# A change to a kernel

A Trainium2 kernel in raw Bass. Each change is traced through the code before it is run; then its result is given, and at the end why.

## The inputs

From the reference program:

~~~python
kernel_name = 'mk_adj_resnorm_d1_adj_r2_a086b0'
_drawn_inputs = setup_inputs
def setup_inputs(seed: int=0):
    np.random.seed(seed)
    _w = jnp.asarray
    def _rec_inputs():
        import jax
        import jax.numpy as jnp
        _gk = jax.random.key(seed)
        x = -0.0005963 + 1.001 * jax.random.normal(jax.random.fold_in(_gk, 1), (2048, 256), jnp.float32)
        _a = jax.random.bernoulli(jax.random.fold_in(_gk, 2), 0.00195312, (2048, 2048))
        _a = jnp.logical_or(_a, jnp.swapaxes(_a, -1, -2))
        _a = jnp.logical_or(_a, jnp.eye(2048, dtype=bool))
        _af = _a.astype(jnp.float32)
        adj = _af
        return (x, adj)
    x, adj = _rec_inputs()
    def _L0_gnn_setup():
        import jax, jax.numpy as jnp
        import numpy as np
        N = 3072
        D_IN = 256
        D_OUT = 256
        DENSITY = 0.005
        key = jax.random.key(seed)
        ks = jax.random.split(key, 12)
        x = jax.random.normal(ks[0], (N, D_IN), dtype=jnp.float32)
        adj_a = (jax.random.uniform(ks[1], (N, N)) < DENSITY).astype(jnp.float32)
        adj_b = (jax.random.uniform(ks[2], (N, N)) < DENSITY).astype(jnp.float32)
        W_sa = jax.random.normal(ks[3], (D_IN, D_OUT), dtype=jnp.float32) * (1.414 / np.sqrt(D_IN + D_OUT))
        a_sa = jax.random.normal(ks[4], (1, 2 * D_OUT), dtype=jnp.float32) * (1.414 / np.sqrt(1 + 2 * D_OUT))
        stdv = 1.0 / np.sqrt(D_OUT)
        W_gcnb = jax.random.uniform(ks[5], (D_IN, D_OUT), minval=-stdv, maxval=stdv, dtype=jnp.float32)
        b_gcnb = jax.random.uniform(ks[6], (D_OUT,), minval=-stdv, maxval=stdv, dtype=jnp.float32)
        s = 1.0 / np.sqrt(2 * D_IN)
        Wa = jax.random.uniform(ks[7], (1, 2 * D_IN), minval=-s, maxval=s, dtype=jnp.float32)
        ba = jax.random.uniform(ks[8], (1,), minval=-s, maxval=s, dtype=jnp.float32)
        Wb = jax.random.uniform(ks[9], (1, 2 * D_IN), minval=-s, maxval=s, dtype=jnp.float32)
        bb = jax.random.uniform(ks[10], (1,), minval=-s, maxval=s, dtype=jnp.float32)
        return {'x': x, 'adj_a': adj_a, 'adj_b': adj_b, 'W_sa': W_sa, 'a_sa': a_sa, 'W_gcnb': W_gcnb, 'b_gcnb': b_gcnb, 'Wa': Wa, 'ba': ba, 'Wb': Wb, 'bb': bb}
    _L0_gnn_all = _L0_gnn_setup()
    _L0_gnn_in = {k: v for k, v in _L0_gnn_all.items() if k in ('W_sa', 'a_sa', 'W_gcnb', 'b_gcnb', 'Wa', 'ba', 'Wb', 'bb')}
    del _L0_gnn_all
    return {'x': x, 'adj': adj, 'L0_gnn_W_sa': _L0_gnn_in['W_sa'], 'L0_gnn_a_sa': _L0_gnn_in['a_sa'], 'L0_gnn_W_gcnb': _L0_gnn_in['W_gcnb'], 'L0_gnn_b_gcnb': _L0_gnn_in['b_gcnb'], 'L0_gnn_Wa': _L0_gnn_in['Wa'], 'L0_gnn_ba': _L0_gnn_in['ba'], 'L0_gnn_Wb': _L0_gnn_in['Wb'], 'L0_gnn_bb': _L0_gnn_in['bb']}
def setup_inputs(seed=0):
    import zlib
    import numpy as np
    out = dict(_drawn_inputs(seed))
    spreads = {}
    factors = {'L0_gnn_a_sa': 2.97, 'L0_gnn_b_gcnb': 8.0, 'L0_gnn_Wa': 2.918}
    for name, (base, spread) in spreads.items():
        noise = np.random.default_rng([zlib.crc32(name.encode()), seed]).standard_normal(out[name].shape)
        drawn = base * np.exp(spread * noise) if base else spread * noise
        out[name] = jnp.asarray(drawn.astype(out[name].dtype))
    for name, factor in factors.items():
        out[name] = (out[name] * factor).astype(out[name].dtype)
    return out
~~~

## The kernel

This version passes the check below. Parts that the changes do not touch are left out, as marked.

~~~python
from contextlib import ExitStack
import concourse.bass as bass
from concourse import mybir
P = 128
ALU = mybir.AluOpType
ACT = mybir.ActivationFunctionType
F32 = mybir.dt.float32
F32R = mybir.dt.float32r
SLOPE = 0.01
EPS_ATTN = 1e-5
EPS_NORM = 1e-5
def gnn_layer(nc, x, adj, W_sa, a_sa, W_gcnb, b_gcnb, Wa, ba, Wb, bb, out):
    N, D = x.shape
    TILES = N // P
    KC = D // P
    QB = 4
    QPT = TILES // QB
    QUADS = TILES * QPT
    GT = 2
    QPG = GT * QPT
    GROUPS = TILES // GT
    BODY_TILES = 2 * GT
    BODY = BODY_TILES * QPT
    TURNS = TILES // BODY_TILES
    LOOK = 4
    PRO = 4
    PRO_TURNS = TILES // PRO
    XR = 2
    C_LR = D
    C_G = D + 2
    C_NBR = C_G + D
    C_OWN = C_NBR + 2
    WC = C_OWN + 2
    HN = D + 2
    GN = D + 2
    with ExitStack() as ctx:
        def sb(name, shape, dt=F32):
            return ctx.enter_context(nc.sbuf_tensor(name, shape, dt))
        def psum(name):
            return ctx.enter_context(nc.psum_tensor(name, [P, 512], F32))
        def sem(name):
            return ctx.enter_context(nc.semaphore(name))
        ident = sb("ident", [P, P])
        ident_r = sb("ident_r", [P, P], F32R)
        w_raw = sb("w_raw", [P, KC, WC])
        w_hi = sb("w_hi", [P, KC, WC], F32R)
        w_lo = sb("w_lo", [P, KC, WC], F32R)
# ... lines 48 to 52 left out
        x_in = sb("x_in", [P, XR, 2, D])
        xT_hi = sb("xT_hi", [P, PRO, D], F32R)
        xT_lo = sb("xT_lo", [P, PRO, D], F32R)
        score_99 = sb("score_99", [P, TILES, 2])
        own_logit = sb("own_logit", [P, TILES, 2])
        node_scale = sb("node_scale", [P, TILES, 1])
        row_eps = sb("row_eps", [P, TILES])
        sl_row = sb("sl_row", [P, N])
        h_hi = sb("h_hi", [P, TILES, HN], F32R)
        h_lo = sb("h_lo", [P, TILES, HN], F32R)
        y_hi = sb("y_hi", [P, TILES, GN], F32R)
        y_lo = sb("y_lo", [P, TILES, GN], F32R)
        adj_in = sb("adj_in", [P, 2, N], F32R)
        expo = sb("expo", [P, 2, TILES, GT * P])
        adjT = sb("adjT", [P, 4, QB * P], F32R)
        e_full = sb("e_full", [P, 2, QB * P])
# ... lines 69 to 77 left out
        tr = [psum(f"tr{i}") for i in range(4)]
        acc_e = [psum(f"acc_e{i}") for i in range(2)]
        acc_g = [psum(f"acc_g{i}") for i in range(2)]
# ... lines 81 to 84 left out
        biases_in = sem("biases_in")
        x_loaded = [sem(f"x_loaded{i}") for i in range(XR)]
        adj_loaded = [sem(f"adj_loaded{i}") for i in range(2)]
        xres_loaded = [sem(f"xres_loaded{i}") for i in range(2)]
        stored = [sem(f"stored{i}") for i in range(BODY_TILES)]
        ident_zero = sem("ident_zero")
        ident_ready = sem("ident_ready")
        ident_r_ready = sem("ident_r_ready")
        zeros_ready = sem("zeros_ready")
        gate_cols_tr = sem("gate_cols_tr")
        score_w = sem("score_w")
# ... lines 96 to 109 left out
        h_lo_ready = sem("h_lo_ready")
# ... lines 111 to 115 left out
        sl_row_ready = sem("sl_row_ready")
        cols_ready = sem("cols_ready")
        row_scale_exp = sem("row_scale_exp")
        expo_arg = sem("expo_arg")
        expo_ready = sem("expo_ready")
        adj_tr = sem("adj_tr")
        adjT_ready = sem("adjT_ready")
        e_ready = sem("e_ready")
        e_hi_ready = sem("e_hi_ready")
# ... lines 125 to 149 left out
        adj_rows = adj.rearrange("(t p) j -> t p j", p=P)
        out_rows = out.rearrange("(t p) d -> t p d", p=P)
        LOADED = 16
        BIASES = 3 * LOADED
        sl_banks = [tr[1], acc_e[1], acc_g[1], acc_e[1]]
        block = ctx.enter_context(nc.Block())
        def exists(it, n):
            return not isinstance(it, int) or BODY * it + n < QUADS
        def has_node_tile(it, s):
            return not isinstance(it, int) or PRO * it + s < TILES
        def run_node_tiles(eng, node_tile):
            for s in range(2):
                node_tile(0, s)
            with eng.Fori(0, PRO_TURNS - 1) as it:
                for s in range(2, 2 + PRO):
                    node_tile(it, s)
        def run_steps(eng, step, head_step):
            for n in range(QPG):
                head_step(n)
            with eng.Fori(0, TURNS - 1) as it:
                for n in range(QPG, QPG + BODY):
                    step(it, n)
            for n in range(QPG, BODY):
                step(TURNS - 1, n)
        @block.sync
        def _(sp):
            nc.sync.dma_start(x_in[:, 0], x_pairs[0]).then_inc(x_loaded[0], 16)
            nc.sync.dma_start(w_raw[:, :, 0:D], W_sa.rearrange("(k p) d -> p k d", p=P)).then_inc(w_sa_in, 16)
            nc.sync.dma_start(a_bcast[:], a_sa[0].partition_broadcast(P)).then_inc(a_in, 16)
            nc.sync.dma_start(w_raw[:, :, C_G:C_G + D],
                              W_gcnb.rearrange("(k p) d -> p k d", p=P)).then_inc(w_gcnb_in, 16)
            nc.sync.dma_start(gate_rows[0:2 * KC, :],
                              Wa.rearrange("o (c p) -> (o c) p", p=P)).then_inc(gate_rows_in, 16)
            nc.sync.dma_start(gate_rows[2 * KC:4 * KC, :],
                              Wb.rearrange("o (c p) -> (o c) p", p=P)).then_inc(gate_rows_in, 16)
            for s in range(1, XR):
                nc.sync.dma_start(x_in[:, s], x_pairs[s]).then_inc(x_loaded[s], 16)
            with sp.Fori(1, TILES // 2 // XR) as it:
                for s in range(XR):
                    sp.wait_ge(xT_tr, 2 * XR * it + 2 * s + 2 - 2 * XR)
                    nc.sync.dma_start(x_in[:, s], x_pairs[XR * it + s]).then_inc(x_loaded[s], 16)
            nc.sync.dma_start(bias_row[:], b_gcnb.partition_broadcast(P)).then_inc(biases_in, 16)
            nc.sync.dma_start(gate_bias[:, 0:1], ba.partition_broadcast(P)).then_inc(biases_in, 16)
            nc.sync.dma_start(gate_bias[:, 1:2], bb.partition_broadcast(P)).then_inc(biases_in, 16)
            for s in range(2):
                nc.sync.dma_start(x_res[:, s], x_rows[s]).then_inc(xres_loaded[s], 16)
            def store_row(t, s):
                sp.wait_ge(out_ready, t + 1)
                nc.sync.dma_start(out_rows[t], row[:, s]).then_inc(stored[s], 16)
            def load_x_res(t, s):
                nc.sync.dma_start(x_res[:, s % 2], x_rows[t]).then_inc(xres_loaded[s % 2], 16)
            with sp.Fori(0, TURNS - 1) as it:
                for s in range(BODY_TILES):
                    store_row(BODY_TILES * it + s, s)
                    load_x_res(BODY_TILES * it + s + 2, s)
            for s in range(BODY_TILES):
                store_row(TILES - BODY_TILES + s, s)
                if s < BODY_TILES - 2:
                    load_x_res(TILES - BODY_TILES + s + 2, s)
            for s in range(BODY_TILES):
                sp.wait_ge(stored[s], LOADED * TURNS)
        @block.gpsimd
        def _(pool):
            nc.gpsimd.memset(ident[:], 0.0).then_inc(ident_zero, 1)
            pool.wait_ge(ident_zero, 1)
            nc.gpsimd.affine_select(out=ident[:], in_=ident[:], compare_op=ALU.not_equal, fill=1.0, base=0,
                                    pattern=[[-1, P]], channel_multiplier=1).then_inc(ident_ready, 1)
            nc.gpsimd.memset(h_hi[:, :, D + 1:D + 2].bitcast(F32), 0.0).then_inc(zeros_ready, 1)
            nc.gpsimd.memset(h_lo[:, :, D + 1:D + 2].bitcast(F32), 0.0).then_inc(zeros_ready, 1)
            nc.gpsimd.memset(norm_consts[:, 0:1], EPS_NORM).then_inc(norm_consts_ready, 1)
            nc.gpsimd.memset(norm_consts[:, 1:2], -0.5).then_inc(norm_consts_ready, 1)
            pool.wait_ge(norm_consts_ready, 2)
            def load_adj(t, s):
                nc.gpsimd.dma_start(adj_in[:, s], adj_rows[t]).then_inc(adj_loaded[s], 16)
            def reload_adj(t, s):
                pool.wait_ge(adj_tr, QPT * t + QPT)
                load_adj(t + 2, s)
            def deviation(t, slot):
                pool.wait_ge(mom_ready, t + 1)
                nc.gpsimd.tensor_tensor(rstd[:, slot], moments[:, slot, 1:2], norm_consts[:, 0:1],
                                        ALU.add).then_inc(var_ready, 1)
                pool.wait_ge(var_ready, t + 1)
                nc.gpsimd.tensor_tensor(rstd[:, slot], rstd[:, slot], norm_consts[:, 1:2],
                                        ALU.pow).then_inc(rstd_ready, 1)
            def normalise(t, s):
                slot = s % 2
                deviation(t, slot)
                pool.wait_ge(rstd_ready, t + 1)
                pool.sem_inc(rstd_seen, 1)
                nc.gpsimd.tensor_scalar(row[:, s], row[:, s], moments[:, slot, 0:1], rstd[:, slot],
                                        ALU.subtract, ALU.mult).then_inc(out_ready, 1)
            pool.wait_ge(w_gcnb_hi, 1)
            nc.gpsimd.tensor_tensor(w_lo[:, :, C_G:C_G + D], w_raw[:, :, C_G:C_G + D],
                                    w_hi[:, :, C_G:C_G + D].bitcast(F32), ALU.subtract).then_inc(w_gcnb_lo, 1)
            pool.wait_ge(x_loaded[0], 2 * LOADED)
            load_adj(0, 0)
            pool.wait_ge(x_loaded[1], 2 * LOADED)
            load_adj(1, 1)
            for s in range(2):
                reload_adj(s, s)
            with pool.Fori(0, TURNS - 1) as it:
                for s in range(BODY_TILES):
                    reload_adj(BODY_TILES * it + s + 2, s % 2)
                    normalise(BODY_TILES * it + s, s)
            for s in range(BODY_TILES - 1):
                normalise(TILES - BODY_TILES + s, s)
            deviation(TILES - 1, (TILES - 1) % 2)
        @block.tensor
        def _(pe):
# ... lines 259 to 267 left out
            def project(it, s):
                pe.wait_ge(xT_hi_ready, PRO * it + s + 1)
                pe.wait_ge(xT_lo_ready, PRO * it + s + 1)
                first_use = isinstance(it, int) and PRO * it + s < 2
                for ps, lo_col, cols, bank_used, done in (
                        (acc_e[s % 2], 0, C_G, h_lo_ready, proj_e_done),
                        (acc_g[s % 2], C_G, WC - C_G, y_lo_ready, proj_g_done)):
                    if not first_use:
                        pe.wait_ge(bank_used, PRO * it + s - 1)
                    if first_use and s == 0 and ps is acc_e[0]:
                        for part in (w_sa_hi, w_sa_lo, score_w_lo):
                            pe.wait_ge(part, 1)
                    if first_use and s == 0 and ps is acc_g[0]:
                        for part in (w_gcnb_hi, w_gcnb_lo, gate_w_lo):
                            pe.wait_ge(part, 1)
                    terms = [(xt, w, k) for k in range(KC) for xt, w in ((xT_hi, w_hi), (xT_hi, w_lo), (xT_lo, w_hi))]
                    for n, (xt, w, k) in enumerate(terms):
                        last = nc.tensor.matmul(ps[:, 0:cols], xt[:, s % PRO, k * P:(k + 1) * P],
                                                w[:, k, lo_col:lo_col + cols],
                                                start=(n == 0), stop=(n == len(terms) - 1))
                    last.then_inc(done, 1)
# ... lines 289 to 291 left out
            pe.wait_ge(gate_rows_in, 2 * LOADED)
            nc.tensor.transpose(tr[3][:, 0:4 * KC], gate_rows[:], ident[0:4 * KC, 0:4 * KC]).then_inc(gate_cols_tr, 1)
            def node_tile(it, s):
                if has_node_tile(it, s + 2):
                    transpose_x(it, s + 2)
                project(it, s)
            run_node_tiles(pe, node_tile)
            def spread_sl(c):
                for b in range(QB):
                    last = nc.tensor.transpose(sl_banks[c][:, b * P:(b + 1) * P],
                                               score_99[:, c * QB + b, 0:1].broadcast_to([P, P]), ident[:])
                last.then_inc(sl_tr, 1)
            def transpose_adj(it, n):
                tile, q = n // QPT, n % QPT
                if q == 0:
                    pe.wait_ge(adj_loaded[tile % 2], (LOADED * (BODY_TILES // 2)) * it + LOADED * (tile // 2 + 1))
                if not (isinstance(it, int) and BODY * it + n < 4):
                    pe.wait_ge(adjT_ready, BODY * it + n - 3)
                for b in range(QB):
                    j = (q * QB + b) * P
                    last = nc.tensor.transpose(tr[n % 4][:, b * P:(b + 1) * P].bitcast(F32R),
                                               adj_in[:, tile % 2, j:j + P], ident_r[:])
                last.then_inc(adj_tr, 1)
            def multiply_adj(it, n):
                tile, q = n // QPT, n % QPT
                ps_g = acc_g[tile % 2]
                if q == 0 and not (isinstance(it, int) and BODY_TILES * it + tile < 2):
                    pe.wait_ge(g_scaled, BODY_TILES * it + tile - 1)
                pe.wait_ge(adjT_ready, BODY * it + n + 1)
                for b in range(QB):
                    j = q * QB + b
                    blk = adjT[:, n % 4, b * P:(b + 1) * P]
                    nc.tensor.matmul(ps_g[:, 0:GN], blk, y_hi[:, j], start=(j == 0), stop=False)
                    last = nc.tensor.matmul(ps_g[:, 0:GN], blk, y_lo[:, j], start=False, stop=(j == TILES - 1))
                last.then_inc(adj_mm_done, 1)
            def multiply_e(it, n):
                tile, q = n // QPT, n % QPT
                ps_e = acc_e[tile % 2]
                if q == 0 and not (isinstance(it, int) and BODY_TILES * it + tile < 2):
                    pe.wait_ge(z_ready, BODY_TILES * it + tile - 1)
                pe.wait_ge(e_hi_ready, BODY * it + n + 1)
                for b in range(QB):
                    j = q * QB + b
                    blk = e_hi[:, n % 4, b * P:(b + 1) * P]
                    nc.tensor.matmul(ps_e[:, 0:HN], blk, h_hi[:, j], start=(j == 0), stop=False)
                    nc.tensor.matmul(ps_e[:, 0:HN], blk, h_lo[:, j], start=False, stop=False)
                pe.wait_ge(e_lo_ready, BODY * it + n + 1)
                for b in range(QB):
                    j = q * QB + b
                    last = nc.tensor.matmul(ps_e[:, 0:HN], e_lo[:, n % 4, b * P:(b + 1) * P], h_hi[:, j],
                                            start=False, stop=(j == TILES - 1))
                last.then_inc(mm_done, 1)
            pe.wait_ge(h_lo_ready, QB)
            spread_sl(0)
            pe.wait_ge(ident_r_ready, 1)
            transpose_adj(0, 0)
            project(PRO_TURNS - 1, PRO - 2)
            pe.wait_ge(sl_row_ready, 1)
            transpose_adj(0, 1)
            project(PRO_TURNS - 1, PRO - 1)
            for n in range(2, LOOK):
                transpose_adj(0, n)
            pe.wait_ge(y_lo_ready, TILES - 1)
            for n in range(QPT - 1):
                multiply_adj(0, n)
            pe.wait_ge(h_lo_ready, TILES)
            spread_sl(1)
            pe.wait_ge(y_lo_ready, TILES)
            multiply_adj(0, QPT - 1)
            spread_sl(2)
            pe.wait_ge(zeros_ready, 2)
            pe.wait_ge(scale_col_lo, 1)
            def head_step(n):
                transpose_adj(0, n + LOOK)
                if n == 2:
                    pe.wait_ge(sl_row_ready, 2)
                    spread_sl(3)
                if n == QPT - 1:
                    pe.wait_ge(sl_row_ready, 3)
                if n == QPT:
                    pe.wait_ge(sl_row_ready, TILES // QB)
                if n >= QPT - 1:
                    multiply_adj(0, n + 1)
                multiply_e(0, n)
            def step(it, n):
                if exists(it, n + LOOK):
                    transpose_adj(it, n + LOOK)
                if exists(it, n + 1):
                    multiply_adj(it, n + 1)
                multiply_e(it, n)
            run_steps(pe, step, head_step)
        @block.scalar
        def _(act):
            act.wait_ge(ident_ready, 1)
            nc.scalar.copy(ident_r[:], ident[:]).then_inc(ident_r_ready, 1)
            def split_x(it, s):
                act.wait_ge(xT_tr, PRO * it + s + 1)
                if not (isinstance(it, int) and PRO * it + s < PRO):
                    act.wait_ge(proj_g_done, PRO * it + s - PRO + 1)
                nc.scalar.copy(xT_hi[:, s % PRO], tr[s % PRO][:, 0:D]).then_inc(xT_hi_ready, 1)
            def take_h(it, s):
                t = PRO * it + s
                act.wait_ge(proj_e_done, PRO * it + s + 1)
                nc.scalar.activation(node_scale[:, bass.ds(t, 1), :], acc_e[s % 2][:, C_LR + 1:C_LR + 2].unsqueeze(1),
                                     ACT.Exp, scale=-SLOPE).then_inc(node_scale_ready, 1)
                act.wait_ge(node_scale_ready, PRO * it + s + 1)
                nc.scalar.mul(h_hi[:, bass.ds(t, 1), 0:D], acc_e[s % 2][:, 0:D].unsqueeze(1),
                              node_scale[:, bass.ds(t, 1), 0]).then_inc(h_hi_ready, 1)
            def take_y(it, s):
                act.wait_ge(proj_g_done, PRO * it + s + 1)
                nc.scalar.copy(y_hi[:, bass.ds(PRO * it + s, 1), :],
                               acc_g[s % 2][:, 0:GN].unsqueeze(1)).then_inc(y_hi_ready, 1)
            def node_tile(it, s):
                take_h(it, s)
                split_x(it, s + 2)
                take_y(it, s)
            split_x(0, 0)
            act.wait_ge(w_sa_in, LOADED)
            nc.scalar.copy(w_hi[:, :, 0:D], w_raw[:, :, 0:D]).then_inc(w_sa_hi, 1)
            split_x(0, 1)
            act.wait_ge(w_gcnb_in, LOADED)
            nc.scalar.copy(w_hi[:, :, C_G:C_G + D], w_raw[:, :, C_G:C_G + D]).then_inc(w_gcnb_hi, 1)
            run_node_tiles(act, node_tile)
            def take_sl(c):
                act.wait_ge(sl_tr, c + 1)
                nc.scalar.copy(sl_row[:, c * QB * P:(c + 1) * QB * P], sl_banks[c][:]).then_inc(sl_row_ready, 1)
            def exponentiate(it, grp, q):
                act.wait_ge(expo_arg, 4 * QPT * it + 2 * (QPT * grp + q) + 2)
                buf = expo[:, grp % 2, QB * q:QB * (q + 1), :]
                nc.scalar.activation(buf, buf, ACT.Exp, scale=-1.0).then_inc(expo_ready, 1)
            def copy_adjT(it, n):
                act.wait_ge(adj_tr, BODY * it + n + 1)
                if not (isinstance(it, int) and BODY * it + n < 4):
                    act.wait_ge(adj_mm_done, BODY * it + n - 3)
                nc.scalar.copy(adjT[:, n % 4], tr[n % 4][:]).then_inc(adjT_ready, 1)
            def round_e(it, n):
                act.wait_ge(e_ready, BODY * it + n + 1)
                if not (isinstance(it, int) and BODY * it + n < 4):
                    act.wait_ge(mm_done, BODY * it + n - 3)
                nc.scalar.copy(e_hi[:, n % 4], e_full[:, n % 2]).then_inc(e_hi_ready, 1)
            def tanh_gates(it, tile):
                slot = tile % 2
                act.wait_ge(logit_ready, BODY_TILES * it + tile + 1)
                nc.scalar.activation(gates[:, slot, 0:2], gates[:, slot, 0:2], ACT.Tanh,
                                     scale=0.5).then_inc(gate_tanh, 1)
            def scale_g(it, tile):
                slot = tile % 2
                act.wait_ge(gate_ready, BODY_TILES * it + tile + 1)
                if not (isinstance(it, int) and BODY_TILES * it + tile < BODY_TILES):
                    act.wait_ge(stored[tile % BODY_TILES], LOADED * it + LOADED * (tile // BODY_TILES))
                nc.scalar.mul(row[:, tile % BODY_TILES], acc_g[slot][:, 0:D], gates[:, slot, 1:2]).then_inc(g_scaled, 1)
            def tanh_z(it, tile):
                act.wait_ge(z_ready, BODY_TILES * it + tile + 1)
                r = row[:, tile % BODY_TILES]
                nc.scalar.activation(r, r, ACT.Tanh, scale=0.5).then_inc(z_tanh, 1)
            take_sl(0)
            copy_adjT(0, 0)
            take_h(PRO_TURNS - 1, PRO - 2)
            take_y(PRO_TURNS - 1, PRO - 2)
            copy_adjT(0, 1)
            take_h(PRO_TURNS - 1, PRO - 1)
            nc.scalar.copy(h_hi[:, :, D], node_scale[:, :, 0]).then_inc(scale_col_hi, 1)
            exponentiate(0, 0, 0)
            take_y(PRO_TURNS - 1, PRO - 1)
            copy_adjT(0, 2)
            copy_adjT(0, 3)
            round_e(0, 0)
            exponentiate(0, 0, 1)
            exponentiate(0, 0, 2)
            round_e(0, 1)
            take_sl(1)
            def step(it, n):
                if exists(it, n + 3) and not (isinstance(it, int) and BODY * it + n == 0):
                    copy_adjT(it, n + 3)
                if exists(it, n + 2):
                    round_e(it, n + 2)
                if n % 2 == 1 and exists(it, n + QPG):
                    exponentiate(it, n // QPG + 1, n % QPG // 2)
                tile, k = n // QPT, n % QPT
                if k == 0 and tile > 1:
                    tanh_z(it, tile - 2)
                if k == 0 and tile > 0:
                    tanh_gates(it, tile - 1)
                if k == 2 and tile > 0:
                    scale_g(it, tile - 1)
            def head_step(n):
                if n == 0:
                    exponentiate(0, 0, 3)
                step(0, n)
                if n in (0, 2):
                    take_sl(2 + n // 2)
                if n == 0:
                    nc.scalar.activation(row_eps[:], score_99[:, :, 0], ACT.Exp,
                                         scale=SLOPE / (1.0 - SLOPE)).then_inc(row_scale_exp, 1)
            run_steps(act, step, head_step)
            tanh_z(TURNS - 1, BODY_TILES - 2)
            tanh_gates(TURNS - 1, BODY_TILES - 1)
# ... lines 489 to 491 left out
        def _(dve):
            def split_x(it, s):
                dve.wait_ge(xT_hi_ready, PRO * it + s + 1)
                nc.vector.tensor_tensor(xT_lo[:, s % PRO], tr[s % PRO][:, 0:D], xT_hi[:, s % PRO].bitcast(F32),
                                        ALU.subtract).then_inc(xT_lo_ready, 1)
            def take_h(it, s):
                t = PRO * it + s
                dve.wait_ge(h_hi_ready, PRO * it + s + 1)
                nc.vector.tensor_scalar(score_99[:, bass.ds(t, 1), :], acc_e[s % 2][:, C_LR:C_LR + 2].unsqueeze(1),
                                        1.0 - SLOPE, None, ALU.mult)
                nc.vector.scalar_tensor_tensor(out=h_lo[:, bass.ds(t, 1), 0:D],
                                               in0=acc_e[s % 2][:, 0:D].unsqueeze(1),
                                               scalar=node_scale[:, bass.ds(t, 1), 0],
                                               in1=h_hi[:, bass.ds(t, 1), 0:D].bitcast(F32),
                                               op0=ALU.mult, op1=ALU.subtract).then_inc(h_lo_ready, 1)
            def take_y(it, s):
                t = PRO * it + s
                dve.wait_ge(y_hi_ready, PRO * it + s + 1)
                nc.vector.tensor_copy(own_logit[:, bass.ds(t, 1), :], acc_g[s % 2][:, GN:GN + 2].unsqueeze(1))
                nc.vector.tensor_tensor(y_lo[:, bass.ds(t, 1), :], acc_g[s % 2][:, 0:GN].unsqueeze(1),
                                        y_hi[:, bass.ds(t, 1), :].bitcast(F32), ALU.subtract).then_inc(y_lo_ready, 1)
            def node_tile(it, s):
                take_h(it, s)
                split_x(it, s + 2)
                take_y(it, s)
# ... lines 517 to 532 left out
            dve.wait_ge(gate_cols_tr, 1)
            nc.vector.tensor_copy(gate_w_hi, gate_cols).then_inc(small_hi, 1)
            dve.wait_ge(small_hi, 2)
            nc.vector.tensor_tensor(w_lo[:, :, C_LR:C_G], w_raw[:, :, C_LR:C_G], w_hi[:, :, C_LR:C_G].bitcast(F32),
                                    ALU.subtract).then_inc(score_w_lo, 1)
            nc.vector.tensor_tensor(w_lo[:, :, C_NBR:C_NBR + 4].rearrange("p k (o b) -> p k o b", o=2),
                                    gate_cols, gate_w_hi.bitcast(F32), ALU.subtract).then_inc(gate_w_lo, 1)
            split_x(0, 1)
            run_node_tiles(dve, node_tile)
            def exponents(it, grp, pair):
                start = (BODY_TILES * P) * it + GT * P * grp
                for j in (2 * pair, 2 * pair + 1):
                    last = nc.vector.tensor_scalar(expo[:, grp % 2, j], sl_row[:, bass.ds(start, GT * P)],
                                                   score_99[:, j, 1:2], 0.0, ALU.add, ALU.max)
                last.then_inc(expo_arg, 1)
            def mask_e(it, n):
                tile, q, grp = n // QPT, n % QPT, n // QPG
                dve.wait_ge(adjT_ready, BODY * it + n + 1)
                dve.wait_ge(expo_ready, 2 * QPT * it + QPT * grp + q + 1)
                if not (isinstance(it, int) and BODY * it + n < 2):
                    dve.wait_ge(e_lo_ready, BODY * it + n - 1)
                nc.vector.scalar_tensor_tensor(
                    out=e_full[:, n % 2].rearrange("p (b i) -> p b i", b=QB),
                    in0=adjT[:, n % 4].bitcast(F32).rearrange("p (b i) -> p b i", b=QB), scalar=0.0,
                    in1=expo[:, grp % 2, q * QB:(q + 1) * QB, (tile % GT) * P:(tile % GT + 1) * P],
                    op0=ALU.not_equal, op1=ALU.mult).then_inc(e_ready, 1)
            def rest_e(it, n):
                dve.wait_ge(e_hi_ready, BODY * it + n + 1)
                nc.vector.tensor_tensor(e_lo[:, n % 4], e_full[:, n % 2], e_hi[:, n % 4].bitcast(F32),
                                        ALU.subtract).then_inc(e_lo_ready, 1)
            def add_logits(it, tile):
                slot = tile % 2
                dve.wait_ge(adj_mm_done, BODY * it + QPT * (tile + 1))
                nc.vector.tensor_tensor(gates[:, slot, 0:2].unsqueeze(1), acc_g[slot][:, D:D + 2].unsqueeze(1),
                                        own_logit[:, bass.ds(BODY_TILES * it + tile, 1), :],
                                        ALU.add).then_inc(logit_ready, 1)
# ... lines 569 to 596 left out
            def add_residual(it, tile):
                slot, done = tile % 2, BODY_TILES * it + tile + 1
                r = row[:, tile % BODY_TILES]
                dve.wait_ge(z_tanh, done)
                dve.wait_ge(xres_loaded[slot], (LOADED * BODY_TILES // 2) * it + LOADED * (tile // 2 + 1))
                nc.vector.scalar_tensor_tensor(out=r, in0=r, scalar=0.5, in1=x_res[:, slot],
                                               op0=ALU.mult, op1=ALU.add).then_inc(y_ready, 1)
                dve.wait_ge(y_ready, done)
                nc.vector.bn_stats(stats[:, slot], r).then_inc(stats_ready, 1)
                dve.wait_ge(stats_ready, done)
                dve.sem_inc(stats_seen, 1)
                nc.vector.bn_aggr(moments[:, slot], stats[:, slot]).then_inc(mom_ready, 1)
            def first_exponents(q):
                for pair in (2 * q, 2 * q + 1):
                    exponents(0, 0, pair)
            dve.wait_ge(h_lo_ready, TILES - 2)
            dve.wait_ge(sl_row_ready, 1)
            first_exponents(0)
            take_h(PRO_TURNS - 1, PRO - 2)
            take_y(PRO_TURNS - 1, PRO - 2)
            take_h(PRO_TURNS - 1, PRO - 1)
            dve.wait_ge(scale_col_hi, 1)
            nc.vector.tensor_tensor(h_lo[:, :, D], node_scale[:, :, 0], h_hi[:, :, D].bitcast(F32),
                                    ALU.subtract).then_inc(scale_col_lo, 1)
            first_exponents(1)
            take_y(PRO_TURNS - 1, PRO - 1)
            mask_e(0, 0)
            first_exponents(2)
            rest_e(0, 0)
            mask_e(0, 1)
            dve.wait_ge(h_lo_ready, TILES)
            first_exponents(3)
            rest_e(0, 1)
            mask_e(0, 2)
            def step(it, n):
                if exists(it, n + QPG):
                    dve.wait_ge(e_ready, BODY * it + n + 3)
                    exponents(it, n // QPG + 1, n % QPG)
                if exists(it, n + 3):
                    mask_e(it, n + 3)
                if exists(it, n + 2):
                    rest_e(it, n + 2)
                tile, k = n // QPT, n % QPT
                if k == 1 and tile > 0:
                    make_gates(it, tile - 1)
                if k == 1 and tile > 1:
                    add_residual(it, tile - 2)
                if k == 2 and tile > 0:
                    make_coef(it, tile - 1)
                if k == 3 and tile > 0:
                    add_bias(it, tile - 1)
                    add_attention(it, tile - 1)
                if k == 3:
                    add_logits(it, tile)
            def head_step(n):
                if n == 2:
                    dve.wait_ge(y_lo_ready, TILES)
                    dve.wait_ge(biases_in, BIASES)
                    for b in range(2):
                        nc.vector.tensor_scalar(own_logit[:, :, b], own_logit[:, :, b], gate_bias[:, b:b + 1], None,
                                                ALU.add).then_inc(cols_ready, 1)
                    dve.wait_ge(row_scale_exp, 1)
                    nc.vector.tensor_scalar(row_eps[:], row_eps[:], EPS_ATTN, None, ALU.mult).then_inc(cols_ready, 1)
                if n == 3:
                    dve.wait_ge(cols_ready, 3)
                if n == QPG - 1:
                    dve.wait_ge(sl_row_ready, TILES // QB)
                step(0, n)
            run_steps(dve, step, head_step)
            add_residual(TURNS - 1, BODY_TILES - 2)
# ... lines 667 to 676 left out
_INS = ['x', 'adj', 'L0_gnn_W_sa', 'L0_gnn_a_sa', 'L0_gnn_W_gcnb', 'L0_gnn_b_gcnb',
        'L0_gnn_Wa', 'L0_gnn_ba', 'L0_gnn_Wb', 'L0_gnn_bb']
_OUTS = [((2048, 256), 'float32')]
def kernel(**inputs):
# ... lines 681 to 686 left out
    for name in _INS:
        a = _np.ascontiguousarray(inputs[name])
        arrays[f"in_{name}_dram"] = a
        args.append(nc.dram_tensor(f"in_{name}_dram", a.shape, _mybir.dt.from_np(a.dtype), kind="ExternalInput").ap())
    for i, (shape, dtype) in enumerate(_OUTS):
        dt = _mybir.dt.from_np(_np.dtype(dtype))
        args.append(nc.dram_tensor(f"out_{i}_dram", shape, dt, kind="ExternalOutput").ap())
# ... lines 694 to 697 left out
~~~

## The check

Each version is built for the chip and then run in the instruction-level simulator with its race detector on. The run must end, and the outputs must be finite and agree with the reference within bounds. A version can fail by a data race, a semaphore race, a deadlock, NaN or inf, wrong values, a read of memory that it has not written, or a refusal by the build. The simulator fills memory that was never written with NaN and refuses most reads of bytes that still belong to an earlier tile. The race detector takes semaphore waits and drains, with what follows from them, as order. Queue order serves between TensorE's matmuls and transposes, except in the row-tile case below; on another engine it does not order a compute instruction's write after an earlier compute instruction's read, whatever the distance. It also counts as data races, when nothing orders them, two engines on one PSUM bank and 32-partition quadrant, reads included; two matmuls from different row tiles of one tiling mode into one bank and quadrant; and two Pool instructions in which different Q7 cores both read or both write the same 16 partitions, the cores being counted from each operand's start partition. A wait on an engine's compute instruction covers its earlier compute instructions. Most reads of SBUF or PSUM bytes last written under another tensor's name are refused, padding included.

## Change 1, to the kernel above

~~~diff
--- before.py
+++ after.py
@@ -6,6 +6,7 @@
 ACT = mybir.ActivationFunctionType
 F32 = mybir.dt.float32
 F32R = mybir.dt.float32r
+BF16 = mybir.dt.bfloat16
 SLOPE = 0.01
 EPS_ATTN = 1e-5
 EPS_NORM = 1e-5
@@ -22,7 +23,6 @@
     BODY_TILES = 2 * GT
     BODY = BODY_TILES * QPT
     TURNS = TILES // BODY_TILES
-    LOOK = 4
     PRO = 4
     PRO_TURNS = TILES // PRO
     XR = 2
@@ -41,7 +41,6 @@
         def sem(name):
             return ctx.enter_context(nc.semaphore(name))
         ident = sb("ident", [P, P])
-        ident_r = sb("ident_r", [P, P], F32R)
         w_raw = sb("w_raw", [P, KC, WC])
         w_hi = sb("w_hi", [P, KC, WC], F32R)
         w_lo = sb("w_lo", [P, KC, WC], F32R)
@@ -53,7 +52,7 @@
         x_in = sb("x_in", [P, XR, 2, D])
         xT_hi = sb("xT_hi", [P, PRO, D], F32R)
         xT_lo = sb("xT_lo", [P, PRO, D], F32R)
-        score_99 = sb("score_99", [P, TILES, 2])
+        score_n99 = sb("score_n99", [P, TILES, 2])
         own_logit = sb("own_logit", [P, TILES, 2])
         node_scale = sb("node_scale", [P, TILES, 1])
         row_eps = sb("row_eps", [P, TILES])
@@ -62,7 +61,8 @@
         h_lo = sb("h_lo", [P, TILES, HN], F32R)
         y_hi = sb("y_hi", [P, TILES, GN], F32R)
         y_lo = sb("y_lo", [P, TILES, GN], F32R)
-        adj_in = sb("adj_in", [P, 2, N], F32R)
+        adj_in = sb("adj_in", [P, 2, N], BF16)
+        adj_turned = sb("adj_turned", [P, 2, TILES, P], BF16)
         expo = sb("expo", [P, 2, TILES, GT * P])
         adjT = sb("adjT", [P, 4, QB * P], F32R)
         e_full = sb("e_full", [P, 2, QB * P])
@@ -85,11 +85,12 @@
         biases_in = sem("biases_in")
         x_loaded = [sem(f"x_loaded{i}") for i in range(XR)]
         adj_loaded = [sem(f"adj_loaded{i}") for i in range(2)]
+        turn_seen = sem("turn_seen")
+        turned = [sem(f"turned{i}") for i in range(2)]
         xres_loaded = [sem(f"xres_loaded{i}") for i in range(2)]
         stored = [sem(f"stored{i}") for i in range(BODY_TILES)]
         ident_zero = sem("ident_zero")
         ident_ready = sem("ident_ready")
-        ident_r_ready = sem("ident_r_ready")
         zeros_ready = sem("zeros_ready")
         gate_cols_tr = sem("gate_cols_tr")
         score_w = sem("score_w")
@@ -116,9 +117,7 @@
         sl_row_ready = sem("sl_row_ready")
         cols_ready = sem("cols_ready")
         row_scale_exp = sem("row_scale_exp")
-        expo_arg = sem("expo_arg")
         expo_ready = sem("expo_ready")
-        adj_tr = sem("adj_tr")
         adjT_ready = sem("adjT_ready")
         e_ready = sem("e_ready")
         e_hi_ready = sem("e_hi_ready")
@@ -151,7 +150,6 @@
         out_rows = out.rearrange("(t p) d -> t p d", p=P)
         LOADED = 16
         BIASES = 3 * LOADED
-        sl_banks = [tr[1], acc_e[1], acc_g[1], acc_e[1]]
         block = ctx.enter_context(nc.Block())
         def exists(it, n):
             return not isinstance(it, int) or BODY * it + n < QUADS
@@ -193,6 +191,15 @@
             nc.sync.dma_start(gate_bias[:, 1:2], bb.partition_broadcast(P)).then_inc(biases_in, 16)
             for s in range(2):
                 nc.sync.dma_start(x_res[:, s], x_rows[s]).then_inc(xres_loaded[s], 16)
+            def turn_adj(it, s):
+                sp.wait_ge(adj_loaded[s % 2], LOADED * (BODY_TILES // 2) * it + LOADED * (s // 2 + 1))
+                sp.sem_inc(turn_seen, 1)
+                if not (isinstance(it, int) and BODY_TILES * it + s < 2):
+                    sp.wait_ge(adjT_ready, BODY * it + QPT * (s - 1))
+                    sp.sem_inc(turn_seen, 1)
+                nc.sync.dma_start_transpose(adj_turned[:, s % 2], adj_in[:, s % 2]).then_inc(turned[s % 2], 16)
+            for s in range(BODY_TILES):
+                turn_adj(0, s)
             def store_row(t, s):
                 sp.wait_ge(out_ready, t + 1)
                 nc.sync.dma_start(out_rows[t], row[:, s]).then_inc(stored[s], 16)
@@ -200,6 +207,7 @@
                 nc.sync.dma_start(x_res[:, s % 2], x_rows[t]).then_inc(xres_loaded[s % 2], 16)
             with sp.Fori(0, TURNS - 1) as it:
                 for s in range(BODY_TILES):
+                    turn_adj(it, s + BODY_TILES)
                     store_row(BODY_TILES * it + s, s)
                     load_x_res(BODY_TILES * it + s + 2, s)
             for s in range(BODY_TILES):
@@ -219,11 +227,11 @@
             nc.gpsimd.memset(norm_consts[:, 0:1], EPS_NORM).then_inc(norm_consts_ready, 1)
             nc.gpsimd.memset(norm_consts[:, 1:2], -0.5).then_inc(norm_consts_ready, 1)
             pool.wait_ge(norm_consts_ready, 2)
-            def load_adj(t, s):
-                nc.gpsimd.dma_start(adj_in[:, s], adj_rows[t]).then_inc(adj_loaded[s], 16)
-            def reload_adj(t, s):
-                pool.wait_ge(adj_tr, QPT * t + QPT)
-                load_adj(t + 2, s)
+            def load_adj(it, s):
+                t = BODY_TILES * it + s
+                if not (isinstance(it, int) and t < 2):
+                    pool.wait_ge(turned[s % 2], LOADED * (BODY_TILES // 2) * it + LOADED * (s // 2))
+                nc.gpsimd.dma_start(adj_in[:, s % 2], adj_rows[t]).then_inc(adj_loaded[s % 2], 16)
             def deviation(t, slot):
                 pool.wait_ge(mom_ready, t + 1)
                 nc.gpsimd.tensor_tensor(rstd[:, slot], moments[:, slot, 1:2], norm_consts[:, 0:1],
@@ -245,11 +253,11 @@
             load_adj(0, 0)
             pool.wait_ge(x_loaded[1], 2 * LOADED)
             load_adj(1, 1)
-            for s in range(2):
-                reload_adj(s, s)
+            for s in range(2, BODY_TILES):
+                load_adj(0, s)
             with pool.Fori(0, TURNS - 1) as it:
                 for s in range(BODY_TILES):
-                    reload_adj(BODY_TILES * it + s + 2, s % 2)
+                    load_adj(it, s + BODY_TILES)
                     normalise(BODY_TILES * it + s, s)
             for s in range(BODY_TILES - 1):
                 normalise(TILES - BODY_TILES + s, s)
@@ -298,20 +306,9 @@
             run_node_tiles(pe, node_tile)
             def spread_sl(c):
                 for b in range(QB):
-                    last = nc.tensor.transpose(sl_banks[c][:, b * P:(b + 1) * P],
-                                               score_99[:, c * QB + b, 0:1].broadcast_to([P, P]), ident[:])
+                    last = nc.tensor.transpose(tr[c][:, b * P:(b + 1) * P],
+                                               score_n99[:, c * QB + b, 0:1].broadcast_to([P, P]), ident[:])
                 last.then_inc(sl_tr, 1)
-            def transpose_adj(it, n):
-                tile, q = n // QPT, n % QPT
-                if q == 0:
-                    pe.wait_ge(adj_loaded[tile % 2], (LOADED * (BODY_TILES // 2)) * it + LOADED * (tile // 2 + 1))
-                if not (isinstance(it, int) and BODY * it + n < 4):
-                    pe.wait_ge(adjT_ready, BODY * it + n - 3)
-                for b in range(QB):
-                    j = (q * QB + b) * P
-                    last = nc.tensor.transpose(tr[n % 4][:, b * P:(b + 1) * P].bitcast(F32R),
-                                               adj_in[:, tile % 2, j:j + P], ident_r[:])
-                last.then_inc(adj_tr, 1)
             def multiply_adj(it, n):
                 tile, q = n // QPT, n % QPT
                 ps_g = acc_g[tile % 2]
@@ -343,47 +340,29 @@
                 last.then_inc(mm_done, 1)
             pe.wait_ge(h_lo_ready, QB)
             spread_sl(0)
-            pe.wait_ge(ident_r_ready, 1)
-            transpose_adj(0, 0)
             project(PRO_TURNS - 1, PRO - 2)
-            pe.wait_ge(sl_row_ready, 1)
-            transpose_adj(0, 1)
             project(PRO_TURNS - 1, PRO - 1)
-            for n in range(2, LOOK):
-                transpose_adj(0, n)
             pe.wait_ge(y_lo_ready, TILES - 1)
             for n in range(QPT - 1):
                 multiply_adj(0, n)
             pe.wait_ge(h_lo_ready, TILES)
-            spread_sl(1)
+            for c in range(1, TILES // QB):
+                spread_sl(c)
             pe.wait_ge(y_lo_ready, TILES)
             multiply_adj(0, QPT - 1)
-            spread_sl(2)
             pe.wait_ge(zeros_ready, 2)
             pe.wait_ge(scale_col_lo, 1)
             def head_step(n):
-                transpose_adj(0, n + LOOK)
-                if n == 2:
-                    pe.wait_ge(sl_row_ready, 2)
-                    spread_sl(3)
-                if n == QPT - 1:
-                    pe.wait_ge(sl_row_ready, 3)
-                if n == QPT:
-                    pe.wait_ge(sl_row_ready, TILES // QB)
                 if n >= QPT - 1:
                     multiply_adj(0, n + 1)
                 multiply_e(0, n)
             def step(it, n):
-                if exists(it, n + LOOK):
-                    transpose_adj(it, n + LOOK)
                 if exists(it, n + 1):
                     multiply_adj(it, n + 1)
                 multiply_e(it, n)
             run_steps(pe, step, head_step)
         @block.scalar
         def _(act):
-            act.wait_ge(ident_ready, 1)
-            nc.scalar.copy(ident_r[:], ident[:]).then_inc(ident_r_ready, 1)
             def split_x(it, s):
                 act.wait_ge(xT_tr, PRO * it + s + 1)
                 if not (isinstance(it, int) and PRO * it + s < PRO):
@@ -414,16 +393,21 @@
             run_node_tiles(act, node_tile)
             def take_sl(c):
                 act.wait_ge(sl_tr, c + 1)
-                nc.scalar.copy(sl_row[:, c * QB * P:(c + 1) * QB * P], sl_banks[c][:]).then_inc(sl_row_ready, 1)
-            def exponentiate(it, grp, q):
-                act.wait_ge(expo_arg, 4 * QPT * it + 2 * (QPT * grp + q) + 2)
-                buf = expo[:, grp % 2, QB * q:QB * (q + 1), :]
-                nc.scalar.activation(buf, buf, ACT.Exp, scale=-1.0).then_inc(expo_ready, 1)
+                nc.scalar.copy(sl_row[:, c * QB * P:(c + 1) * QB * P], tr[c][:]).then_inc(sl_row_ready, 1)
+            def exponentiate(it, grp, pair):
+                start = (BODY_TILES * P) * it + GT * P * grp
+                for j in (2 * pair, 2 * pair + 1):
+                    last = nc.scalar.activation(expo[:, grp % 2, j], sl_row[:, bass.ds(start, GT * P)], ACT.Exp,
+                                                bias=score_n99[:, j, 1:2])
+                last.then_inc(expo_ready, 1)
             def copy_adjT(it, n):
-                act.wait_ge(adj_tr, BODY * it + n + 1)
+                tile, q = n // QPT, n % QPT
+                if q == 0:
+                    act.wait_ge(turned[tile % 2], LOADED * (BODY_TILES // 2) * it + LOADED * (tile // 2 + 1))
                 if not (isinstance(it, int) and BODY * it + n < 4):
                     act.wait_ge(adj_mm_done, BODY * it + n - 3)
-                nc.scalar.copy(adjT[:, n % 4], tr[n % 4][:]).then_inc(adjT_ready, 1)
+                nc.scalar.copy(adjT[:, n % 4].rearrange("p (b i) -> p b i", b=QB),
+                               adj_turned[:, tile % 2, q * QB:(q + 1) * QB]).then_inc(adjT_ready, 1)
             def round_e(it, n):
                 act.wait_ge(e_ready, BODY * it + n + 1)
                 if not (isinstance(it, int) and BODY * it + n < 4):
@@ -444,29 +428,36 @@
                 act.wait_ge(z_ready, BODY_TILES * it + tile + 1)
                 r = row[:, tile % BODY_TILES]
                 nc.scalar.activation(r, r, ACT.Tanh, scale=0.5).then_inc(z_tanh, 1)
+            def first_exponentials(q):
+                for pair in (2 * q, 2 * q + 1):
+                    exponentiate(0, 0, pair)
+            act.wait_ge(h_lo_ready, TILES - 2)
             take_sl(0)
+            act.wait_ge(sl_row_ready, 1)
             copy_adjT(0, 0)
             take_h(PRO_TURNS - 1, PRO - 2)
             take_y(PRO_TURNS - 1, PRO - 2)
             copy_adjT(0, 1)
             take_h(PRO_TURNS - 1, PRO - 1)
             nc.scalar.copy(h_hi[:, :, D], node_scale[:, :, 0]).then_inc(scale_col_hi, 1)
-            exponentiate(0, 0, 0)
+            first_exponentials(0)
             take_y(PRO_TURNS - 1, PRO - 1)
             copy_adjT(0, 2)
+            round_e(0, 0)
+            first_exponentials(1)
             copy_adjT(0, 3)
-            round_e(0, 0)
-            exponentiate(0, 0, 1)
-            exponentiate(0, 0, 2)
             round_e(0, 1)
+            first_exponentials(2)
+            act.wait_ge(h_lo_ready, TILES)
+            first_exponentials(3)
             take_sl(1)
             def step(it, n):
                 if exists(it, n + 3) and not (isinstance(it, int) and BODY * it + n == 0):
                     copy_adjT(it, n + 3)
                 if exists(it, n + 2):
                     round_e(it, n + 2)
-                if n % 2 == 1 and exists(it, n + QPG):
-                    exponentiate(it, n // QPG + 1, n % QPG // 2)
+                if exists(it, n + QPG):
+                    exponentiate(it, n // QPG + 1, n % QPG)
                 tile, k = n // QPT, n % QPT
                 if k == 0 and tile > 1:
                     tanh_z(it, tile - 2)
@@ -475,14 +466,14 @@
                 if k == 2 and tile > 0:
                     scale_g(it, tile - 1)
             def head_step(n):
-                if n == 0:
-                    exponentiate(0, 0, 3)
                 step(0, n)
                 if n in (0, 2):
                     take_sl(2 + n // 2)
                 if n == 0:
-                    nc.scalar.activation(row_eps[:], score_99[:, :, 0], ACT.Exp,
-                                         scale=SLOPE / (1.0 - SLOPE)).then_inc(row_scale_exp, 1)
+                    nc.scalar.activation(row_eps[:], score_n99[:, :, 0], ACT.Exp,
+                                         scale=-SLOPE / (1.0 - SLOPE)).then_inc(row_scale_exp, 1)
+                if n == QPG - 1:
+                    act.wait_ge(sl_row_ready, TILES // QB)
             run_steps(act, step, head_step)
             tanh_z(TURNS - 1, BODY_TILES - 2)
             tanh_gates(TURNS - 1, BODY_TILES - 1)
@@ -497,8 +488,8 @@
             def take_h(it, s):
                 t = PRO * it + s
                 dve.wait_ge(h_hi_ready, PRO * it + s + 1)
-                nc.vector.tensor_scalar(score_99[:, bass.ds(t, 1), :], acc_e[s % 2][:, C_LR:C_LR + 2].unsqueeze(1),
-                                        1.0 - SLOPE, None, ALU.mult)
+                nc.vector.tensor_scalar(score_n99[:, bass.ds(t, 1), :], acc_e[s % 2][:, C_LR:C_LR + 2].unsqueeze(1),
+                                        SLOPE - 1.0, None, ALU.mult)
                 nc.vector.scalar_tensor_tensor(out=h_lo[:, bass.ds(t, 1), 0:D],
                                                in0=acc_e[s % 2][:, 0:D].unsqueeze(1),
                                                scalar=node_scale[:, bass.ds(t, 1), 0],
@@ -539,23 +530,17 @@
                                     gate_cols, gate_w_hi.bitcast(F32), ALU.subtract).then_inc(gate_w_lo, 1)
             split_x(0, 1)
             run_node_tiles(dve, node_tile)
-            def exponents(it, grp, pair):
-                start = (BODY_TILES * P) * it + GT * P * grp
-                for j in (2 * pair, 2 * pair + 1):
-                    last = nc.vector.tensor_scalar(expo[:, grp % 2, j], sl_row[:, bass.ds(start, GT * P)],
-                                                   score_99[:, j, 1:2], 0.0, ALU.add, ALU.max)
-                last.then_inc(expo_arg, 1)
             def mask_e(it, n):
                 tile, q, grp = n // QPT, n % QPT, n // QPG
                 dve.wait_ge(adjT_ready, BODY * it + n + 1)
-                dve.wait_ge(expo_ready, 2 * QPT * it + QPT * grp + q + 1)
+                dve.wait_ge(expo_ready, 4 * QPT * it + 2 * QPT * grp + 2 * q + 2)
                 if not (isinstance(it, int) and BODY * it + n < 2):
                     dve.wait_ge(e_lo_ready, BODY * it + n - 1)
                 nc.vector.scalar_tensor_tensor(
                     out=e_full[:, n % 2].rearrange("p (b i) -> p b i", b=QB),
                     in0=adjT[:, n % 4].bitcast(F32).rearrange("p (b i) -> p b i", b=QB), scalar=0.0,
                     in1=expo[:, grp % 2, q * QB:(q + 1) * QB, (tile % GT) * P:(tile % GT + 1) * P],
-                    op0=ALU.not_equal, op1=ALU.mult).then_inc(e_ready, 1)
+                    op0=ALU.not_equal, op1=ALU.min).then_inc(e_ready, 1)
             def rest_e(it, n):
                 dve.wait_ge(e_hi_ready, BODY * it + n + 1)
                 nc.vector.tensor_tensor(e_lo[:, n % 4], e_full[:, n % 2], e_hi[:, n % 4].bitcast(F32),
@@ -606,32 +591,19 @@
                 dve.wait_ge(stats_ready, done)
                 dve.sem_inc(stats_seen, 1)
                 nc.vector.bn_aggr(moments[:, slot], stats[:, slot]).then_inc(mom_ready, 1)
-            def first_exponents(q):
-                for pair in (2 * q, 2 * q + 1):
-                    exponents(0, 0, pair)
-            dve.wait_ge(h_lo_ready, TILES - 2)
-            dve.wait_ge(sl_row_ready, 1)
-            first_exponents(0)
             take_h(PRO_TURNS - 1, PRO - 2)
             take_y(PRO_TURNS - 1, PRO - 2)
             take_h(PRO_TURNS - 1, PRO - 1)
             dve.wait_ge(scale_col_hi, 1)
             nc.vector.tensor_tensor(h_lo[:, :, D], node_scale[:, :, 0], h_hi[:, :, D].bitcast(F32),
                                     ALU.subtract).then_inc(scale_col_lo, 1)
-            first_exponents(1)
+            mask_e(0, 0)
             take_y(PRO_TURNS - 1, PRO - 1)
-            mask_e(0, 0)
-            first_exponents(2)
             rest_e(0, 0)
             mask_e(0, 1)
-            dve.wait_ge(h_lo_ready, TILES)
-            first_exponents(3)
             rest_e(0, 1)
             mask_e(0, 2)
             def step(it, n):
-                if exists(it, n + QPG):
-                    dve.wait_ge(e_ready, BODY * it + n + 3)
-                    exponents(it, n // QPG + 1, n % QPG)
                 if exists(it, n + 3):
                     mask_e(it, n + 3)
                 if exists(it, n + 2):
@@ -659,8 +631,6 @@
                     nc.vector.tensor_scalar(row_eps[:], row_eps[:], EPS_ATTN, None, ALU.mult).then_inc(cols_ready, 1)
                 if n == 3:
                     dve.wait_ge(cols_ready, 3)
-                if n == QPG - 1:
-                    dve.wait_ge(sl_row_ready, TILES // QB)
                 step(0, n)
             run_steps(dve, step, head_step)
             add_residual(TURNS - 1, BODY_TILES - 2)
~~~

### Trace

1. The hunks, in order.
- Header: `BF16` added, `LOOK` and `ident_r` dropped. `score_99` becomes `score_n99`. `adj_in` becomes BF16 [P,2,2048], and `adj_turned` BF16 [P,2,16,128] is new.
- Semaphores: `turn_seen` and `turned[0..1]` are added. `ident_r_ready`, `expo_arg`, `adj_tr` and `sl_banks` are dropped.
- SP: `turn_adj` issues DMA transposes, four before the store loop and one per tile inside it.
- Pool: `load_adj(it, s)` waits on `turned`.
- PE: `spread_sl(c)` writes `tr[c]`. `transpose_adj` and the `sl_row_ready` waits go.
- ACT: `take_sl` reads `tr[c]`. `exponentiate` reads `sl_row` with a bias. `copy_adjT` reads `adj_turned`. The prologue is reordered, and `row_eps` has a negated scale.
- DVE: scores are scaled by `SLOPE - 1.0`. `exponents` is gone, `mask_e` has a new count and `ALU.min`, and three kinds of wait are removed.

2. Constants: TILES=16, QPT=4, QPG=8, BODY=16, TURNS=4, BODY_TILES=4. Per partition, `adj_in` falls from 16384 to 8192 bytes, `adj_turned` adds 8192, and `ident_r` frees 512. Space shrinks.

3. Are the operands of the new DMAs legal? The load casts F32 to BF16 and is issued by `nc.gpsimd`. The Trainium skill's DMA page ties casts to SWDGE, so this holds. The transpose is issued from SP, has a 2-byte dtype and 128 partitions, and writes SBUF, as the same page asks. The output [128,16,128] holds one 128x128 block per 128 input columns, which is `adj_turned[p,t,i] = adj_in[i,128t+p]`. That page also asks for 32-byte alignment. The slot offset of 4096 bytes is aligned; the base depends on the allocator and cannot be derived here. Only SP transposes, so there is one crossbar stream.

4. Is `adj_in` overwritten too early? Tile 2 waits `turned[0]` >= 16, so tile 0 is transposed. `load_adj(0, 4)` waits 32, so tile 2 is transposed. At it=2, s=7 (tile 15) the wait is 64+48=112 on `turned[1]`. Tiles 1,3,...,13 are seven transposes, giving 112. The count is exact.

5. SP's counts: tile 0 waits `adj_loaded[0]` >= 16. `turn_adj(0, 4)` waits 48, for tiles 0, 2 and 4. Tile 15 at it=2, s=7 waits 64+64=128, which is eight loads. Tile t waits `adjT_ready` >= 4(t-1), all four quads of tile t-2, so ACT has finished reading that `adj_turned` slot. For tile 15 that is 32+24=56.

6. Can two increments in flight meet one `turned` or `adj_loaded` wait? Transpose t+2 follows load t+2, which follows Pool's wait for transpose t. It also follows `adjT_ready`, hence ACT's wait for transpose t. Load t+2 follows SP's own wait on load t through `turned`. Each semaphore therefore has one DMA outstanding, and neighbouring tiles use different semaphores. `turn_seen` is incremented only by SP and no printed line waits on it.

7. `copy_adjT(it, n)`: n=0 waits `turned[0]` >= 16. At it=2, n=24 (tile 6), it waits 64+64=128 on `turned[0]`, which is tile 14, the eighth transpose. Overwriting `adjT[:, n % 4]` needs the PE and DVE readers of quad n-4 finished. PE is covered by `adj_mm_done` >= n-3. For DVE, ACT has already passed `round_e(n-2)` in steady state, and `round_e(2)` before copying quad 4, so `mask_e(n-4)` is complete. Both shapes are [P,4,128], and 0/1 survives BF16 and F32R.

8. PSUM banks: `spread_sl(0)` writes `tr[0]`, last holding x tile 12. `project` of tile 12 waited `xT_hi_ready` and `xT_lo_ready` >= 13, so both readers are done. `spread_sl(1..3)` follow projects 14 and 15, which close `tr[1]` (13), `tr[2]` (14) and `tr[3]` (15). No later matmul writes `tr`. ACT reads `tr[c]` after `sl_tr` >= c+1, while PE may be writing only higher-numbered banks. This also leaves `acc_e[1]` and `acc_g[1]` free, so the removed PE waits on `sl_row_ready` have nothing left to guard. Tile 15's readers are covered by `h_lo_ready` 16 and `y_lo_ready` 16.

9. Does ACT read scores before DVE writes them? ACT waits `h_lo_ready` >= 14 before pairs 0 to 5 (j up to 11), and >= 16 before pairs 6 and 7. The score write precedes the counted DVE instruction. Group 0 and group 1 read `sl_row` columns 0 to 511, chunk 0, behind `sl_row_ready` >= 1. Group 2 starts at step 8, after the wait for 4 at head step 7. The last start is 1024+768=1792, ending at 2048 exactly.

10. The removed DVE wait `e_ready` >= n+3 guarded `expo`. Is ACT now free to overwrite a slot being read? At step 8 ACT writes `expo[:, 0]` pair 0. Just before it, `round_e(10)` waits `e_ready` >= 11, so quads 0 to 7 are masked. At it=2, n=16, `round_e` index 18 waits 32+19=51, while group 5 ended at quad 47. The order closes.

11. `mask_e` wants `16*it + 8*grp + 2*q + 2`. Quad 0 needs 2, quad 3 needs 8, quad 8 needs 10. Each exponentiate call adds one, eight per group. The last group, it=3, grp=1, q=3, needs 48+8+6+2=64, equal to 8 groups of 8.

12. Prologue for deadlock. ACT: slice 0, copy 0, take 14, copy 1, take_h 15, the scale column, exponentials to 2, take_y 15. DVE: takes 14, take_h 15, column residual, `mask_e(0, 0)` (needs 2), take_y 15. ACT then copies 2 and rounds 0; exponentials reach 4, which allows mask 1, and 6 allows mask 2. Rest 1 needs only round 1, which precedes them. PE needs copies 0 to 2 before `spread_sl(1)`, and ACT reaches `take_sl(1)` after them. Head step 1's copy 4 needs `adj_mm_done` 1, already given. No cycle.

13. SP blocks on transposes in front of stores. `turn_adj(0, 3)` needs `adjT_ready` 8, from ACT step 4, before any `stored` wait. In the loop, tile t+4 needs 4(t+3) copies, reached at step 4t+8. ACT needs `store` t only at step 4t+22. The transpose of tile t+4 is needed at step 4t+13, behind store t-1, whose residual runs at step 4t+5. Pool's load t+4 needs only transpose t+2. `load_x_res` t+2 serves step 4t+17. All run ahead of need.

14. Values: old `exp(-max(z,0))` equals new `min(1, exp(-z))`, and mask 0 with a non-negative exponential gives 0. `row_eps` has two negations that cancel. Could Exp overflow? Score std is about 16 x 0.0624 x 2.97, or 3, so the two-score sum should stay near 20 in size, far below 88.

15. Remaining removed waits. `e_full` reuse keeps `e_lo_ready` and, through `e_hi_ready`, ACT's read. `e_lo` reuse keeps `mm_done` through `round_e`. `moments` reuse still goes through `out_ready`, `load_x_res` and `xres_loaded`. `row_eps` reads scores after `h_lo_ready` 16. ACT's dropped `ident_ready` wait served only `ident_r`. PE's own wait for `ident` would be in the unprinted lines of the tensor block.

16. Forecast: a pass. The riskiest new access is ACT's write into `expo` without DVE's former guard, closed by `act.wait_ge(e_ready, BODY * it + n + 1)` in the preceding `round_e`. What remains is whether the builder accepts the 3-D transpose output and its base alignment.

Verdict before the run: it passes the check (chance of passing: 84 in 100).

### Result

The version deadlocked.

~~~text
DeadlockException: Deadlock detected!
simulate(): machine quiescent with 40 timeline(s) still parked — deadlock:
  core 0 I-1540: parked on SemWait { wait: SyncWait { sync_type: semaphore, id: 111, ant_name: Some("turned1"), wait_mode: sem_ge_imm, wait_value: Some(16), wait_reg: None }, receive_overhead_ns: 4 }
  core 0 I-2099: parked on SemWait { wait: SyncWait { sync_type: semaphore, id: 147, ant_name: Some("adjT_ready"), wait_mode: sem_ge_imm, wait_value: Some(5), wait_reg: None }, receive_overhead_ns: 11 }
  core 0 I-230: parked on SemWait { wait: SyncWait { sync_type: semaphore, id: 111, ant_name: Some("turned1"), wait_mode: sem_ge_imm, wait_value: Some(32), wait_reg: None }, receive_overhead_ns: 8 }
  core 0 I-628: parked on SemWait { wait: SyncWait { sync_type: semaphore, id: 147, ant_name: Some("adjT_ready"), wait_mode: sem_ge_imm, wait_value: Some(5), wait_reg: None }, receive_overhead_ns: 29 }
~~~

## Trying a fix

Only four of the 40 parked timelines are printed. The wait `turned1` >= 32 fits Pool's `load_adj(1, 1)`. The change made the first parameter `it` instead of a tile number, but left this call alone. It now means `t` = 4*1 + 1 = 5, so the first-use exemption fails and the wait is 16*2*1 + 16*0 = 32, two transposes of odd tiles. Tile 1 is never loaded, so SP's `turn_adj(0, 1)` cannot pass `adj_loaded[1]` >= 16. ACT's `copy_adjT(0, 4)` then waits for `turned1` >= 16, and PE's `multiply_adj(0, 4)` and DVE's `mask_e(0, 4)` wait for `adjT_ready` >= 5. A repair must load tile 1 without a wait. Passing `it` = 0 does so and keeps the helper's count. The other calls already use the new meaning: `load_adj(0, 0)`, `load_adj(0, s)` and `load_adj(it, s + BODY_TILES)`.

~~~diff
--- before.py
+++ after.py
@@ -253,5 +253,5 @@
             load_adj(0, 0)
             pool.wait_ge(x_loaded[1], 2 * LOADED)
-            load_adj(1, 1)
+            load_adj(0, 1)
             for s in range(2, BODY_TILES):
                 load_adj(0, s)
~~~

With `it` = 0 and `s` = 1, tile 1 goes into slot 1 at once and raises `adj_loaded[1]` to 16. Transpose 1 then gives `turned[1]` 16, which releases `copy_adjT(0, 4)` and the load of tile 3; later counts follow the same sequence. No space or instruction is added. The deadlock may have hidden a later race or a mistake in the transposed layout, but the recounted waits on `expo`, `adjT` and `adj_turned` close, so a pass is likely. Chance of passing: 88 in 100.

The patched version passed the check.

The run confirms that `load_adj(0, 1)` cures the fault: Pool now issues the load on which `turned[1]` depends. It adds no order, gives up no part of the change, and leaves no printed call to mend; the patched version was not run on a chip. "A repair must load tile 1 without a wait" holds only for the wait on `turned[1]`, since `pool.wait_ge(x_loaded[1], 2 * LOADED)` still stands before the call.

## Why change 1 failed

A wait that is not yet met and whose only increments depend on the waiting engine's own later instruction never ends. The rule comes from the code: SP raises `turned[1]` only by transposing an odd tile, and the first such transpose needs a Pool load that stands behind Pool's wait.

Before the change the same call text was right. The first argument was the tile, and `load_adj` held no wait; the wait stood in `reload_adj`, called after both first loads. A chip would hang too; that is not run.

The trace in hindsight. No step visited the call `load_adj(1, 1)`, which stands in the diff as an unchanged line between changed ones. Step 1 noted the signature `load_adj(it, s)`. Step 4 then evaluated tile 2, `load_adj(0, 4)` and tile 15, and took it for granted that the prologue loaded tiles 0 and 1. Substituting (1, 1) into the printed body would have exposed the wrong tile and the wait.

"The count is exact" in step 4 is therefore false for the prologue. Step 6's one outstanding load per semaphore presupposes a load of tile 1 that is never issued. Step 12 is false as well: for copy 4 it checked only `adj_mm_done`, omitted the wait on `turned[1]` that applies at q = 0, and concluded "No cycle". Step 13's claim that all loads and transposes run ahead of need falls with it. The operand doubts that step 16 kept open were not the failure: the patched version, with the same transposes, passed the build and the check.

To carry over. When a change gives a helper's parameter a new meaning, evaluate every remaining call with its literal arguments, unchanged context lines included. If the helper also gained a wait, trace who can raise that semaphore from the first call on.
